# A change to a kernel

A Trainium2 kernel in raw Bass. Each change is traced through the code before it is run; then its result is given, and at the end why.

## The inputs

From the reference program:

~~~python
kernel_name = 'mk_decoder_preln_d4_seqx_r4_610c40'
~~~

The reference program's inputs, by name, type and shape:

~~~text
x: float32 [8, 256, 256]
ctx_1024: float32 [8, 256, 256]
mask_Bx1xSxS2_ik0: int32 [8, 1, 256, 256]
mask_Bx1xS2_ik0: int32 [8, 1, 256]
mask_BxS2_bk1: bool [8, 256]
L0_attn_in_proj_w: float32 [4864, 256]
L0_attn_in_proj_b: float32 [4864]
L0_attn_conv_w: float32 [2304, 4]
L0_attn_dt_bias: float32 [32]
L0_attn_A_log: float32 [32]
L0_attn_L: float32 [32, 15]
L0_attn_D: float32 [32]
L0_attn_norm_w: float32 [2048]
L0_attn_out_proj_w: float32 [256, 2048]
L0_attn_out_proj_b: float32 [256]
L0_xattn_Wq: float32 [256, 256]
L0_xattn_bq: float32 [256]
L0_xattn_Wk: float32 [256, 256]
L0_xattn_bk: float32 [256]
L0_xattn_Wv: float32 [256, 256]
L0_xattn_bv: float32 [256]
L0_xattn_Wo: float32 [256, 256]
L0_xattn_bo: float32 [256]
L0_ffn_gate_w: float32 [8, 256]
L0_ffn_gate_b: float32 [8]
L0_ffn_w1: float32 [8, 256, 256]
L0_ffn_b1: float32 [8, 256]
L0_ffn_w3: float32 [8, 256, 256]
L0_ffn_b3: float32 [8, 256]
L0_ffn_w2: float32 [8, 256, 256]
L0_ffn_b2: float32 [8, 256]
L0_ffn_ws1: float32 [512, 256]
L0_ffn_bs1: float32 [512]
L0_ffn_ws3: float32 [512, 256]
L0_ffn_bs3: float32 [512]
L0_ffn_ws2: float32 [256, 512]
L0_ffn_bs2: float32 [256]
L1_attn_Wq: float32 [256, 256]
L1_attn_Wk: float32 [256, 256]
L1_attn_Wv: float32 [256, 256]
L1_attn_Wo: float32 [256, 256]
L1_attn_bo: float32 [256]
L1_attn_w: float32 [16]
L1_attn_v: float32 [16]
L1_xattn_Wv: float32 [256, 256]
L1_xattn_Wk: float32 [256, 256]
L1_xattn_Wq: float32 [256, 256]
L1_xattn_Wo: float32 [256, 256]
L1_xattn_bo: float32 [256]
L1_ffn_w_gate: float32 [768, 256]
L1_ffn_w_up: float32 [768, 256]
L1_ffn_w_down: float32 [256, 768]
L2_attn_A: float32 [64]
L2_attn_B: float32 [64, 256]
L2_attn_C: float32 [256, 64]
L2_attn_D: float32 [256]
L2_attn_log_dt: float32 [256]
L2_ffn_switch_w: float32 [256, 8]
L2_ffn_switch_b: float32 [8]
L2_ffn_w1: float32 [8, 256, 1024]
L2_ffn_b1: float32 [8, 1024]
L2_ffn_w2: float32 [8, 1024, 256]
L2_ffn_b2: float32 [8, 256]
L3_attn_Wq: float32 [256, 256]
L3_attn_bq: float32 [256]
L3_attn_Wk: float32 [256, 256]
L3_attn_bk: float32 [256]
L3_attn_Wv: float32 [256, 256]
L3_attn_bv: float32 [256]
L3_attn_gamma: float32 [256]
L3_attn_beta: float32 [256]
L3_xattn_Wq: float32 [256, 512]
L3_xattn_Wkv: float32 [256, 1024]
L3_xattn_Wo: float32 [512, 256]
L3_xattn_ln_x_g: float32 [256]
L3_xattn_ln_x_b: float32 [256]
L3_xattn_ln_l_g: float32 [256]
L3_xattn_ln_l_b: float32 [256]
L3_xattn_ln_o_g: float32 [256]
L3_xattn_ln_o_b: float32 [256]
L3_ffn_gate_w: float32 [8, 256]
L3_ffn_we_gate: float32 [8, 256, 256]
L3_ffn_we_up: float32 [8, 256, 256]
L3_ffn_we_down: float32 [8, 256, 256]
L3_ffn_ws_gate: float32 [512, 256]
L3_ffn_ws_up: float32 [512, 256]
L3_ffn_ws_down: float32 [256, 512]
~~~

## The kernel

This version passes the check below. Parts that the changes do not touch are left out, as marked.

~~~python
from contextlib import ExitStack
import numpy as np
import concourse.bass as bass
from concourse import mybir
P = 128
B, T, D = 8, 256, 256
N = B * T
NT = N // P
KD = D // P
TB = T // P
BLK = 512
NBLK = N // BLK
# ... lines 13 to 19 left out
AX = mybir.AxisListType
ROWS = 4
# ... lines 22 to 35 left out
class Ring:
    def __init__(self, sig, name, bufs):
        self.filled, self.emptied, self.bufs = sig(name + "_filled"), sig(name + "_emptied"), bufs
        self.n_in = self.n_out = 0
    def claim(self, eng):
        if self.n_in >= len(self.bufs):
            eng.wait_ge(self.emptied, self.n_in - len(self.bufs) + 1)
        self.n_in += 1
        return self.bufs[(self.n_in - 1) % len(self.bufs)]
    def fill(self, ins):
        ins.then_inc(self.filled, 1)
    def take(self, eng):
        self.n_out += 1
        eng.wait_ge(self.filled, self.n_out)
        return self.bufs[(self.n_out - 1) % len(self.bufs)]
    def empty(self, ins):
        ins.then_inc(self.emptied, 1)
# ... lines 53 to 59 left out
class Core:
    def __init__(self, nc, ctx, dram):
# ... lines 62 to 66 left out
        self.xT = sb("x_feat", [P, KD, N])
        self.ident = sb("ident", [P, P])
        self.banks = [ctx.enter_context(nc.psum_tensor(f"bank{i}", [P, BLK], F32)) for i in range(8)]
# ... lines 70 to 72 left out
        nc, sig = self.nc, Signals(self.nc, tag)
# ... lines 74 to 89 left out
    sig = Signals(nc, tag)
# ... lines 91 to 110 left out
    sig = Signals(nc, tag)
# ... lines 112 to 172 left out
def mixture(c, tag, n_routed, n_shared, M, gated, top, biases, renorm=False, capacity=None, parts=1, per_turn=2):
# ... lines 174 to 179 left out
    with ExitStack() as stack:
# ... lines 181 to 348 left out
        sig = Signals(nc, tag + "_ex")
        steps = [(i, n) for i in range(per_turn) for n in range(NBLK)]
        passes = ((0, 0), (0, 1), (1, 0))
        def turn(group, more):
            n_split = per_turn if more else per_turn - 1
            with nc.Block() as block:
# ... lines 355 to 400 left out
                def _(act):
                    if biases:
                        act.wait_ge(sig("bias_t"), 1)
                    for s, (i, n) in enumerate(steps):
                        for m in range(M):
                            q = s * M + m
                            if q >= 2:
                                act.wait_ge(lin_ring.emptied if gated else sig("hl"), q - 1)
                            bank = up_ring.take(act)
                            up_ring.empty(nc.scalar.activation((silu if gated else h)[q % 2][:], bank[:], act_fn,
                                                               bias=bias_t[:, 0, i, m:m + 1] if biases else 0.0))
# ... lines 412 to 426 left out
                def _(dve):
                    if biases:
                        nc.vector.tensor_copy(bias_t[:], b_all[:, :, bass.ts(group, per_turn), :]).then_inc(sig("bias_t"), 1)
                        dve.wait_ge(sig("bias_t"), 1)
                    nc.vector.tensor_copy(comb_t[:], comb[:, bass.ts(group, per_turn), :]).then_inc(sig("comb_t"), 1)
                    dve.wait_ge(sig("comb_t"), 1)
                    def high(s):
                        i, n = steps[s]
                        for m in range(M):
                            q = s * M + m
                            if gated:
                                dve.wait_ge(up_ring.emptied, q + 1)
# ... lines 439 to 444 left out
                                dve.wait_ge(lin_ring.emptied, q + 1)
                            else:
                                dve.wait_ge(up_ring.emptied, q + 1)
# ... lines 448 to 450 left out
                    def add_out(s):
                        i, n = steps[s]
                        for half in range(2):
                            bank = out_ring.take(dve)
                            if s and half == 0:
                                dve.wait_ge(out_ring.emptied, 2 * s)
# ... lines 457 to 478 left out
def softmax_attention(c, tag, H, rows, MQ, KT, DV, kind, scale, norm=None):
    nc, w = c.nc, c.dram
    NK, C = KT * P, H * DV
    causal = kind == "decay"
    twins = 2 if rows == 16 else 1
    DS = DV * twins
    HT = P // DS
    KC = C // P
    if causal:
        items = [(h, [(0, 0, P), (1, P, 2 * P)]) for h in range(H)]
    elif NK == T:
        items = [(h, [(0, 0, NK), (1, NK, NK)]) for h in range(H)]
    else:
        items = [(h, [(t, 0, NK)]) for h in range(H) for t in range(TB)]
    n, S = len(items), len(items[0][1])
    W = sum(nk for _, _, nk in items[0][1])
    LAG = 4 + twins
    BEHIND = LAG - 2 - causal
    with ExitStack() as stack:
        sb = c.tiles(stack, tag)
        xb = [sb(f"xb{i}", [P, KD, T]) for i in range(2)]
        cb = [sb(f"cb{i}", [P, KD, T]) for i in range(2)]
        qT = [sb(f"qT{i}", [P, MQ, T]) for i in range(2)]
        kT = [sb(f"kT{i}", [P, twins * MQ, NK]) for i in range(2)]
        v = [sb(f"v{i}", [P, KT, twins * C]) for i in range(2)]
        s_sb = [sb(f"s{i}", [P, W]) for i in range(4)]
        p_sb = [sb(f"p{i}", [P, W]) for i in range(LAG)]
        pT = [sb(f"pT{i}", [P, W]) for i in range(3)]
        nmax = [sb(f"nmax{i}", [P, n, S]) for i in range(2)]
        rsum = [sb(f"rsum{i}", [P, n, S]) for i in range(2)]
        bias = [sb(f"bias{i}", [P, TB if kind == "pairs" else 1, NK]) for i in range(2)]
# ... lines 510 to 512 left out
        cT = sb("cT", [P, KC, T])
# ... lines 514 to 529 left out
        if kind == "decay":
            rhat = sb("rhat", [P, H, 3 * P])
            dist = sb("dist", [P, 3 * P])
            future = sb("future", [P, P])
# ... lines 534 to 538 left out
        if kind == "decay":
            sig = Signals(nc, tag + "_rh")
            with nc.Block() as block:
                @block.vector
                def _(dve):
                    ch = Chain(dve, sig("dve_chain"))
                    for h in range(H):
                        nc.vector.tensor_scalar(rhat[:, h, P:], dist[:, P:], wh[:, h:h + 1], -1.0, ALU.mult, ALU.mult).then_inc(sig("minus_wr"), 1)
                    dve.wait_ge(sig("exped"), 1)
                    nc.vector.tensor_scalar(ev[:], ev[:], 1.0, scale, ALU.add, ALU.mult).then_inc(sig("numerator"), 1)
                    for h in range(H):
                        dve.wait_ge(sig("exped"), h + 2)
                        ch.link(nc.vector.tensor_scalar(rhat[:, h, P:], rhat[:, h, P:], 1.0, None, ALU.add))
                        nc.vector.reciprocal(rhat[:, h, P:], rhat[:, h, P:]).then_inc(sig("inverse"), 1)
                @block.scalar
                def _(act):
                    nc.scalar.activation(ev[:], vh[:], ACT.Exp).then_inc(sig("exped"), 1)
                    for h in range(H):
                        act.wait_ge(sig("minus_wr"), h + 1)
                        nc.scalar.activation(rhat[:, h, P:], rhat[:, h, P:], ACT.Exp, bias=vh[:, h:h + 1]).then_inc(sig("exped"), 1)
                @block.gpsimd
                def _(pool):
                    pool.wait_ge(sig("numerator"), 1)
                    for h in range(H):
                        pool.wait_ge(sig("inverse"), h + 1)
                        by = lambda k: ev[:, h:h + 1].to_broadcast([P, k])
                        nc.gpsimd.tensor_tensor(rhat[:, h, 0:P], rhat[:, h, 2 * P:], by(P), ALU.mult).then_inc(sig("first_tile"), 1)
                        pool.wait_ge(sig("first_tile"), h + 1)
                        nc.gpsimd.tensor_tensor(rhat[:, h, P:], rhat[:, h, P:], by(2 * P), ALU.mult)
            sig.clear()
            sig.close()
        if twins == 2:
            sig = Signals(nc, tag + "_z")
            with nc.Block() as block:
                @block.gpsimd
                def _(pool):
                    for v_ in v:
                        nc.gpsimd.memset(v_[:], 0.0)
            sig.clear()
            sig.close()
        sig = Signals(nc, tag)
        with nc.Fori(0, B // ROWS) as turn:
            with nc.Block() as block:
                s_ring = Ring(sig, "s", c.banks[0:3])
                t_ring = Ring(sig, "t", c.banks[3:5])
                acc = c.banks[5:7]
                out_bank = c.banks[7]
                row_of = lambda r: turn * ROWS + r
# ... lines 587 to 604 stand in the diff
                def parts(h):
                    p0 = h // twins * twins * rows
                    return p0 // P, h % twins * MQ + p0 // P, slice(p0 % P, p0 % P + twins * rows)
                @block.sync
                def _(sp):
                    for r in range(ROWS if kind != "decay" else 0):
                        if r >= 2:
                            sp.wait_ge(sig("bias"), r - 1)
                        if kind == "pairs":
                            sp.dma_start(mask[r % 2][:], w["mask_pairs"][row_of(r)]).then_inc(sig(f"mask{r % 2}"), 16)
                        if kind == "latent":
                            sp.dma_start(mask[r % 2][:, 0, :], w["mask_bool"][row_of(r)].to_broadcast([P, T])).then_inc(sig(f"mask{r % 2}"), 16)
                @block.tensor
                def _(pe):
                    def project(r):
                        pe.wait_ge(sig("sliced_x"), r + 1)
                        pe.wait_ge(sig("sliced_c"), r + 1)
                        for i in range(0, MQ, 2):
                            bank = t_ring.claim(pe)
                            for m in range(i, i + 2):
                                for k in range(KD):
                                    last = nc.tensor.matmul(bank[:, (m - i) * T:(m - i + 1) * T], wq[:, k, m * P:(m + 1) * P],
                                                            xb[r % 2][:, k, :], start=(k == 0), stop=(k == KD - 1))
                            t_ring.fill(last)
                        for i in range(0, MQ * (NK // T), 2):
                            bank = s_ring.claim(pe)
                            for j in (i, i + 1):
                                m, part = j % MQ, j // MQ
                                src = source(part * TB, r)[0]
                                for k in range(KD):
                                    last = nc.tensor.matmul(bank[:, (j - i) * T:(j - i + 1) * T], wk[:, k, m * P:(m + 1) * P],
                                                            src[:, k, :], start=(k == 0), stop=(k == KD - 1))
                            s_ring.fill(last)
                        for i in range(KT):
                            bank = t_ring.claim(pe)
                            src, j = source(i, r)
                            for k in range(KD):
# ... lines 642 to 681 stand in the diff
                        pe.wait_ge(sig("cT"), TB * (r + 1))
                        for t in range(TB):
                            for k in range(KC):
# ... lines 685 to 696 stand in the diff
                        for i in range(KT):
                            bank = t_ring.take(act)
                            for e in range(twins):
# ... lines 700 to 720 stand in the diff
                            act.wait_ge(sig("projected"), r)
# ... lines 722 to 732 stand in the diff
                        for i, (h, segs) in enumerate(items):
                            g = r * n + i
                            pool.wait_ge(sig("reciprocal"), g + 1)
                            if len({nk for _, _, nk in segs}) == 1:
                                both = p_sb[g % LAG][:].rearrange("p (e s) -> p e s", e=S)
                                last = nc.gpsimd.tensor_tensor(both, both, rsum[r % 2][:, i, :].unsqueeze(2).to_broadcast([P, S, NK]), ALU.mult)
                            else:
                                for e, (t, at, nk) in enumerate(segs):
                                    one = p_sb[g % LAG][:, at:at + nk]
                                    last = nc.gpsimd.tensor_tensor(one, one, rsum[r % 2][:, i, e:e + 1].to_broadcast([P, nk]), ALU.mult)
                            last.then_inc(sig("divided"), 1)
                @block.vector
# ... lines 745 to 753 stand in the diff
                        if kind == "pairs":
                            ch.link(vec.tensor_scalar(b_[:], m_[:], 0.0, -1.0, ALU.not_equal, ALU.add))
                            vec.tensor_scalar(b_[:], b_[:], 1e20 * scale, None, ALU.mult).then_inc(sig("bias"), 1)
                            dve.wait_ge(sig("bias"), r + 1)
                        if kind == "latent":
                            vec.memset(b_[:, :, T:NK], 0.0)
                            ch.link(vec.tensor_scalar(b_[:, :, 0:T], m_[:], 0.0, -1.0, ALU.not_equal, ALU.add))
                            vec.tensor_scalar(b_[:, :, 0:T], b_[:, :, 0:T], 3e38, None, ALU.mult).then_inc(sig("bias"), 1)
                            dve.wait_ge(sig("bias"), r + 1)
                        for i in range(0, MQ * (NK // T), 2):
                            bank = s_ring.take(dve)
                            m, part = i % MQ, i // MQ
                            feats = bank[:].rearrange("p (m t) -> p m t", m=2)
                            if twins == 1:
                                last = vec.tensor_copy(kT[r % 2][:, m:m + 2, part * T:(part + 1) * T], feats)
                            else:
                                for e in range(2):
# ... lines 771 to 823 stand in the diff
                        if r:
                            dve.wait_ge(sig("added"), r)
                        proj = out_bank[:].rearrange("p (t d) -> p t d", t=TB)
                        rowwise = lambda a: a[:].unsqueeze(1).to_broadcast([P, TB, D])
                        if kind == "latent":
                            for t in range(TB):
                                last = vec.bn_stats(stats[:, t, :], proj[:, t, :])
# ... lines 831 to 836 left out
                            ch.link(vec.reciprocal(rstd[:, :, 2], rstd[:, :, 1]))
                            for t in range(TB):
                                last = vec.tensor_scalar(y[:, t, :], proj[:, t, :], mv[:, t, 0:1], rstd[:, t, 2:3], ALU.subtract, ALU.mult)
                            last.then_inc(sig("out_read"), 1)
                            dve.wait_ge(sig("out_read"), r + 1)
                            ch.link(vec.tensor_tensor(y[:], y[:], rowwise(og), ALU.mult))
                            ch.link(vec.tensor_tensor(y[:], y[:], rowwise(ob), ALU.add))
                        else:
# ... lines 845 to 852 stand in the diff
    softmax_attention(c, "L1a", 16, 16, 2, 2, 16, "decay", 0.25)
def layer1_xattn(c):
    softmax_attention(c, "L1x", 16, 16, 2, 2, 16, "pairs", 0.25)
def layer2_xattn(c):
    nc, w = c.nc, c.dram
    normalise(c, "n2x", c.x, dstT=c.xT)
    with ExitStack() as stack:
        sb = c.tiles(stack, "L2x")
        xb, cb, v = ([sb(f"{n}{i}", [P, TB, D]) for i in range(k)] for n, k in (("xb", 3), ("cb", 2), ("v", 3)))
        mask = [sb(f"mask{i}", [P, T], I32) for i in range(2)]
        bias = [sb(f"bias{i}", [P, T]) for i in range(2)]
        scores, prob, probT = ([sb(f"{n}{i}", [P, T]) for i in range(3)] for n in ("scores", "prob", "probT"))
        nmax, rsum = sb("nmax", [P, TB * ROWS]), sb("rsum", [P, TB * ROWS])
        y = [sb(f"y{i}", [P, D]) for i in range(2)]
        sig = Signals(nc, "L2x")
        with nc.Fori(0, B // ROWS) as turn:
            with nc.Block() as block:
                s_ring = Ring(sig, "s", c.banks[0:3])
                t_ring = Ring(sig, "t", c.banks[3:5])
                o_ring = Ring(sig, "o", c.banks[5:8])
                row_of = lambda r: turn * ROWS + r
                items = [(r, t) for r in range(ROWS) for t in range(TB)]
                n = len(items)
                @block.sync
                def _(sp):
                    for r in range(ROWS):
                        if r >= 2:
                            sp.wait_ge(sig("bias"), r - 1)
                        sp.dma_start(mask[r % 2][:], w["mask_keys"][row_of(r)].to_broadcast([P, T])).then_inc(sig(f"mask{r % 2}"), 16)
                @block.tensor
                def _(pe):
                    for i in range(n + 3):
                        if i < n:
                            r, t = items[i]
                            pe.wait_ge(sig("sliced_x"), r + 1)
                            pe.wait_ge(sig("sliced_c"), r + 1)
                            bank = s_ring.claim(pe)
                            for k in range(KD):
                                last = nc.tensor.matmul(bank[:, 0:T], xb[r % 3][:, k, t * P:(t + 1) * P], cb[r % 2][:, k, :],
                                                        start=(k == 0), stop=(k == KD - 1))
                            s_ring.fill(last)
                        if 2 <= i < n + 2:
                            j = i - 2
                            bank = t_ring.claim(pe)
                            pe.wait_ge(sig("exp"), j + 1)
                            for k in range(TB):
                                last = nc.tensor.transpose(bank[:, k * P:(k + 1) * P], prob[j % 3][:, k * P:(k + 1) * P], c.ident[:])
                            t_ring.fill(last)
                        if i >= 3:
                            j = i - 3
                            bank = o_ring.claim(pe)
                            pe.wait_ge(t_ring.emptied, j + 1)
                            pe.wait_ge(sig("sliced_v"), items[j][0] + 1)
# ... lines 906 to 910 left out
                def _(act):
                    def slice_row(r):
                        if r >= 3:
                            act.wait_ge(o_ring.filled, TB * (r - 2))
                        nc.scalar.activation(xb[r % 3][:], c.xT[:, :, bass.ts(row_of(r), T)], ACT.Copy).then_inc(sig("sliced_x"), 1)
                        nc.scalar.activation(v[r % 3][:], c.ctx[:, bass.ts(row_of(r), TB), :], ACT.Copy).then_inc(sig("sliced_v"), 1)
                    slice_row(0)
                    for i in range(n + 1):
                        if i % TB == 0 and i // TB + 1 < ROWS:
                            slice_row(i // TB + 1)
                        if i < n:
                            act.wait_ge(sig("max"), i + 1)
                            nc.scalar.activation(prob[i % 3][:], scores[i % 3][:], ACT.Exp, bias=nmax[:, i:i + 1],
                                                 accum_out=rsum[:, i:i + 1]).then_inc(sig("exp"), 1)
# ... lines 925 to 931 left out
                def _(dve):
                    ch = Chain(dve, sig("dve_chain"))
                    vec = nc.vector
                    def add(i):
# ... lines 936 to 939 left out
                        dve.wait_ge(o_ring.emptied, i + 1)
                        xr = c.x[:, bass.ts(row_of(r) * TB + t, 1), :].rearrange("p a d -> p (a d)")
                        vec.tensor_tensor(xr, xr, y[i % 2][:], ALU.add).then_inc(sig("added"), 1)
                    for i, (r, t) in enumerate(items):
                        if t == 0:
                            if r >= 2:
                                dve.wait_ge(s_ring.filled, TB * (r - 1))
                            vec.tensor_copy(cb[r % 2][:], c.ctxT[:, :, bass.ts(row_of(r), T)]).then_inc(sig("sliced_c"), 1)
                            dve.wait_ge(sig(f"mask{r % 2}"), 16 * (r // 2 + 1))
                            vec.tensor_scalar(bias[r % 2][:], mask[r % 2][:], -1e9, None, ALU.mult).then_inc(sig("bias"), 1)
                            dve.wait_ge(sig("bias"), r + 1)
                        bank = s_ring.take(dve)
                        if i >= 3:
                            dve.wait_ge(sig("exp"), i - 2)
                        s_ring.empty(vec.scalar_tensor_tensor(out=scores[i % 3][:], in0=bank[:, 0:T], scalar=1.0 / 16.0, in1=bias[r % 2][:],
                                                              op0=ALU.mult, op1=ALU.add))
                        dve.wait_ge(s_ring.emptied, i + 1)
                        vec.tensor_reduce(nmax[:, i:i + 1], scores[i % 3][:], AX.X, ALU.max, negate=True).then_inc(sig("max"), 1)
# ... lines 958 to 977 left out
def layer1_ffn(c):
# ... lines 979 to 982 left out
    with ExitStack() as stack:
# ... lines 984 to 988 left out
        def scale_of(ch, vec, t, factor=None):
# ... lines 990 to 998 left out
        def quantise(ch, vec, a, t, low=True):
# ... lines 1000 to 1003 left out
        with ExitStack() as inner:
# ... lines 1005 to 1009 left out
            with nc.Block() as block:
# ... lines 1011 to 1034 left out
                def _(pool):
                    pool.wait_ge(sig("x_max"), 1)
                    nc.gpsimd.partition_all_reduce(s["x"][:, 0:1], s["x"][:, 0:1], P, bass.bass_isa.ReduceOp.max).then_inc(sig("x_all"), 1)
# ... lines 1038 to 1060 left out
        sig = Signals(nc, "L1f_u")
# ... lines 1062 to 1171 left out
        sig = Signals(nc, "L1f_d")
# ... lines 1173 to 1197 left out
def layer2_attn(c):
    nc, w = c.nc, c.dram
    L, S = 64, 64
    START = (L - 1) // 2
    PAD = L - START - 1
    W = PAD + T + START + 1
    ON_TENSOR, ON_VECTOR, ON_GPSIMD = (list(range(*r)) for r in ((0, 20), (20, 49), (49, L)))
    with ExitStack() as stack:
# ... lines 1206 to 1252 left out
        acc = sb("acc", [P, KD, B, T])
# ... lines 1254 to 1256 left out
        sig = Signals(nc, "L2a")
# ... lines 1258 to 1328 left out
def layer3_attn(c):
    nc, w = c.nc, c.dram
    H, DH = 16, 16
    with ExitStack() as stack:
# ... lines 1333 to 1349 left out
        sig = Signals(nc, "L3a")
        with nc.Fori(0, B // 2) as turn:
            with nc.Block() as block:
# ... lines 1353 to 1370 left out
                def _(pe):
                    for r in range(2):
                        xb = xb_r[r]
# ... lines 1374 to 1475 left out
def layer0_xattn(c):
    nc, w = c.nc, c.dram
    H, DH, NA, LAG = 16, 16, 4, 2
    with ExitStack() as stack:
# ... lines 1480 to 1482 left out
        causal = sb("causal", [P, 3 * P])
        ones, twin = sb("ones", [P, P]), sb("twin", [P, 2])
        xb, cb = ([sb(f"{n}{i}", [P, KD, T]) for i in range(2)] for n in ("xb", "cb"))
# ... lines 1486 to 1492 left out
        cT, y = sb("cT", [P, KD, T]), sb("y", [P, TB, D])
# ... lines 1494 to 1498 left out
        sig = Signals(nc, "L0x_z")
# ... lines 1500 to 1505 left out
        sig = Signals(nc, "L0x")
        with nc.Fori(0, B // ROWS) as turn:
            with nc.Block() as block:
                s_ring = Ring(sig, "s", c.banks[0:3])
                t_ring = Ring(sig, "t", c.banks[3:5])
                acc, out_bank = c.banks[5:7], c.banks[7]
                row_of = lambda r: turn * ROWS + r
                stages = []
# ... lines 1514 to 1516 left out
                s_at = lambda r: r * (H + 1) + 1
                @block.tensor
                def _(pe):
                    mm = nc.tensor.matmul
                    def project(r):
                        pe.wait_ge(sig("sliced"), 2 * (r + 1))
                        for ring, weights, src in ((t_ring, wq, xb[r % 2]), (s_ring, wv, cb[r % 2])):
                            bank = ring.claim(pe)
                            for m in range(KD):
                                for kd in range(KD):
                                    last = mm(bank[:, m * T:(m + 1) * T], weights[:, kd, m * P:(m + 1) * P], src[:, kd, :],
                                              start=(kd == 0), stop=(kd == KD - 1))
                            ring.fill(last)
                        bank = t_ring.claim(pe)
                        for t in range(TB):
                            for kd in range(KD):
                                last = mm(bank[:, t * D:(t + 1) * D], cb[r % 2][:, kd, t * P:(t + 1) * P], wk[:, kd, :],
                                          start=(kd == 0), stop=(kd == KD - 1))
                        t_ring.fill(last)
                    def attend(r):
                        q_, v_, k_, k2_ = q[r % 2], v[r % 2], k[r % 2], k2[r % 2]
                        pe.wait_ge(sig("q"), r + 1)
                        pe.wait_ge(s_ring.emptied, s_at(r))
                        for i in range(H + LAG):
                            if i < H:
                                bank = s_ring.claim(pe)
                                m, e, ps = i // 8, i % 2, slice(32 * (i % 8 // 2), 32 * (i % 8 // 2) + 32)
# ... lines 1544 to 1568 left out
                    def output(r):
                        if r:
                            pe.wait_ge(sig("out_read"), r)
                        pe.wait_ge(sig("cT"), TB * (r + 1))
                        for t in range(TB):
                            for kd in range(KD):
                                last = mm(out_bank[:, t * D:(t + 1) * D], cT[:, kd, t * P:(t + 1) * P], wo[:, kd, :],
                                          start=(kd == 0), stop=(kd == KD - 1))
                        last.then_inc(sig("projected"), 1)
# ... lines 1578 to 1601 left out
                def _(dve):
# ... lines 1603 to 1605 left out
                    def project(r):
                        bank = t_ring.take(dve)
                        if r:
                            dve.wait_ge(sig("q"), r)
                        for m in range(KD):
                            cols = slice(m * T, (m + 1) * T)
                            vec.tensor_scalar(eq[:, m, :], bank[:, cols], bq[:, m:m + 1], 0.0, ALU.add, ALU.min)
                            last = vec.tensor_scalar(rq[:, m, :], bank[:, cols], bq[:, m:m + 1], 0.0, ALU.add, ALU.max)
                        t_ring.empty(last)
                        dve.wait_ge(t_ring.emptied, t_ring.n_out)
                        vec.sem_inc(sig("q_raw"), 1)
                        bank = s_ring.take(dve)
                        for m in range(KD):
                            for e in range(2):
                                last = vec.tensor_scalar(v[r % 2][:, e, m, :], bank[:, m * T:(m + 1) * T], bv[:, m:m + 1], twin[:, e:e + 1],
                                                         ALU.add, ALU.mult)
                        s_ring.empty(last)
                        bank = t_ring.take(dve)
                        t_ring.empty(vec.tensor_tensor(rk[:], bank[:].rearrange("p (t d) -> p t d", t=TB), wide(bk), ALU.add))
                        dve.wait_ge(t_ring.emptied, t_ring.n_out)
                        vec.sem_inc(sig("k_raw"), 1)
                        vec.tensor_scalar(ek[:], rk[:], 0.0, None, ALU.min).then_inc(sig("k_min"), 1)
                        dve.wait_ge(sig("exp"), 2 * (r + 1))
                        flat = lambda a: a[:].rearrange("p t d -> p (t d)")
                        vec.scalar_tensor_tensor(out=flat(k[r % 2]), in0=flat(rk), scalar=0.0, in1=flat(ek),
                                                 op0=ALU.max, op1=ALU.add).then_inc(sig("k"), 1)
                    def attend(r):
                        for h in range(H):
                            bank = s_ring.take(dve)
                            g = r * H + h
                            if g >= NA:
                                dve.wait_ge(sig("weighted"), g - NA + 1)
                            s_ring.empty(vec.tensor_tensor(att[g % NA][:], bank[:, 0:3 * P], causal[:], ALU.mult))
                            if h == 3:
                                bank, d = t_ring.take(dve), den[r % 2]
                                t_ring.empty(vec.tensor_tensor(d[:], q[r % 2][:], bank[:].rearrange("p (m t) -> p m t", m=KD), ALU.mult))
                                dve.wait_ge(t_ring.emptied, t_ring.n_out)
                                vec.tensor_scalar(d[:], d[:], 1e-6, None, ALU.add).then_inc(sig("den"), 1)
                                dve.wait_ge(sig("den"), r + 1)
                            if 4 <= h < 4 + KD:
                                d = den[r % 2][:, h - 4, :]
                                vec.reciprocal(d, d).then_inc(sig("inverse"), 1)
                    def output(r):
                        dve.wait_ge(sig("inverse"), KD * (r + 1))
                        dve.wait_ge(sig("weighted"), H * (r + 1))
                        for t in range(TB):
                            ts = slice(t * P, (t + 1) * P)
                            vec.tensor_tensor(cT[:, :, ts], acc[t][:, 0:D].rearrange("p (m t) -> p m t", m=KD), den[r % 2][:, :, ts],
                                              ALU.mult).then_inc(sig("cT"), 1)
                        dve.wait_ge(sig("projected"), r + 1)
                        if r:
                            dve.wait_ge(sig("added"), r)
                        vec.tensor_tensor(y[:], out_bank[:].rearrange("p (t d) -> p t d", t=TB), wide(bo), ALU.add).then_inc(sig("out_read"), 1)
                        dve.wait_ge(sig("out_read"), r + 1)
                        xr = c.x[:, bass.ts(row_of(r), TB), :]
                        vec.tensor_tensor(xr, xr, y[:], ALU.add).then_inc(sig("added"), 1)
# ... lines 1662 to 1665 left out
def layer0_attn(c):
    nc, w = c.nc, c.dram
    H, HD, DI, KC = 32, 64, 2048, 4
# ... lines 1669 to 1674 left out
    with ExitStack() as stack:
# ... lines 1676 to 1695 left out
        xb = sb("xb", [P, KD, T])
# ... lines 1697 to 1715 left out
        sig = Signals(nc, "L0a_c")
# ... lines 1717 to 1735 left out
        sig = Signals(nc, "L0a")
        with nc.Fori(0, B) as b:
            with nc.Block() as block:
# ... lines 1739 to 1747 left out
                def _(pe):
                    mm, tp = nc.tensor.matmul, nc.tensor.transpose
                    def project(p):
                        bank = ra.claim(pe)
                        for j in range(2):
                            for k in range(KD):
                                last = mm(bank[:, j * T:(j + 1) * T], wx[:, k, (2 * p + j) * P:(2 * p + j + 1) * P], xb[:, k, :],
                                          start=(k == 0), stop=(k == KD - 1))
                        ra.fill(last)
# ... lines 1757 to 1842 left out
                def _(act):
# ... lines 1844 to 1866 left out
                    for i in range(2):
                        for m in range(0, MH, 2):
                            bank = ra.take(act)
                            for j in range(2):
                                last = a(pre[:, i, m + j, :], bank[:, j * T:(j + 1) * T], ACT.Identity, bias=bd[:, i, m + j:m + j + 1],
                                         scale=lcol[:, m + j:m + j + 1] if i == 0 else 1.0)
# ... lines 1873 to 2201 left out
        sig = Signals(nc, "last")
# ... lines 2203 to 2220 left out
~~~

## The check

Each version is built for the chip and then run in the instruction-level simulator with its race detector on. The run must end, and the outputs must be finite and agree with the reference within bounds. A version can fail by a data race, a semaphore race, a deadlock, NaN or inf, wrong values, a read of memory that it has not written, or a refusal by the build. The simulator fills memory that was never written with NaN and refuses most reads of bytes that still belong to an earlier tile.

## Change 1, to the kernel above

~~~diff
--- before.py
+++ after.py
@@ -587,18 +587,14 @@
                 q_banks = MQ // 2
                 k_banks = MQ * (NK // T) // 2
                 v_banks = KT
-                stages = []
-                for r in range(ROWS):
-                    stages += [("project", r)] if r == 0 else []
-                    stages += [("attend", r)] + ([("project", r + 1)] if r + 1 < ROWS else []) + [("output", r)]
-                def counts(project, attend, output):
-                    before, at = 0, {}
-                    for stage in stages:
-                        at[stage] = before
-                        before += {"project": project, "attend": attend, "output": output}[stage[0]]
-                    return at
-                t_at = counts(q_banks + v_banks, n, 0)
-                s_at = counts(k_banks, n, 0)
+                total = ROWS * n
+                t_bufs = q_banks + v_banks
+                def t_projection(r):
+                    return max(0, r * n - LAG) + t_bufs * r
+                def t_item(g):
+                    return g + t_bufs * min(ROWS, (g + LAG) // n + 1)
+                def s_item(g):
+                    return g + k_banks * (g // n + 1)
                 def source(i, r):
                     x_, c_ = xb[r % 2], cb[r % 2]
                     return (c_, i) if kind == "pairs" else (x_, i) if kind == "decay" else ((c_, i) if i < TB else (x_, i - TB))
@@ -642,40 +638,6 @@
                                 last = nc.tensor.matmul(bank[:, 0:C], src[:, k, j * P:(j + 1) * P], wv[:, k, :],
                                                         start=(k == 0), stop=(k == KD - 1))
                             t_ring.fill(last)
-                    def attend(r):
-                        qT_, kT_, v_ = qT[r % 2], kT[r % 2], v[r % 2]
-                        pe.wait_ge(t_ring.emptied, t_at["project", r] + q_banks)
-                        pe.wait_ge(s_ring.emptied, s_at["project", r] + k_banks)
-                        for i in range(n + LAG + 1):
-                            if i < n:
-                                h, segs = items[i]
-                                m, mk, ps = parts(h)
-                                bank = s_ring.claim(pe)
-                                for t, at, nk in segs:
-                                    last = nc.tensor.matmul(bank[:, at:at + nk], qT_[ps, m, t * P:(t + 1) * P], kT_[ps, mk, 0:nk],
-                                                            start=True, stop=True)
-                                s_ring.fill(last)
-                            if LAG <= i < n + LAG:
-                                j = i - LAG
-                                bank = t_ring.claim(pe)
-                                pe.wait_ge(sig("divided"), r * n + j + 1)
-                                for b in range(W // P):
-                                    last = nc.tensor.transpose(bank[:, b * P:(b + 1) * P], p_sb[(r * n + j) % LAG][:, b * P:(b + 1) * P], c.ident[:])
-                                t_ring.fill(last)
-                            if i > LAG:
-                                j = i - LAG - 1
-                                h, segs = items[j]
-                                if j == 0 and r:
-                                    pe.wait_ge(sig("cT"), TB * r)
-                                pe.wait_ge(t_ring.emptied, t_at["attend", r] + j + 1)
-                                e, u = h % twins, h // twins
-                                rows_out, tile = slice(u % HT * DS, (u % HT + 1) * DS), u // HT
-                                for t, at, nk in segs:
-                                    for kt in range(nk // P):
-                                        last = nc.tensor.matmul(acc[t][rows_out, tile * P:(tile + 1) * P], v_[:, kt, e * C + u * DS:e * C + (u + 1) * DS],
-                                                                pT[(r * n + j) % 3][:, at + kt * P:at + (kt + 1) * P],
-                                                                start=(e == 0 and kt == 0), stop=(e == twins - 1 and kt == nk // P - 1))
-                                last.then_inc(sig("weighted"), 1)
                     def output(r):
                         if r:
                             pe.wait_ge(sig("out_read"), r)
@@ -685,12 +647,52 @@
                                 last = nc.tensor.matmul(out_bank[:, t * D:(t + 1) * D], cT[:, k, t * P:(t + 1) * P], wo[:, k, :],
                                                         start=(k == 0), stop=(k == KC - 1))
                         last.then_inc(sig("projected"), 1)
-                    for stage, r in stages:
-                        {"project": project, "attend": attend, "output": output}[stage](r)
+                    for g in range(total + LAG + 1):
+                        if g < total:
+                            r, i = divmod(g, n)
+                            if i == 0:
+                                project(r)
+                                pe.wait_ge(t_ring.emptied, t_projection(r) + q_banks)
+                                pe.wait_ge(s_ring.emptied, s_item(g))
+                            h, segs = items[i]
+                            m, mk, ps = parts(h)
+                            bank = s_ring.claim(pe)
+                            for t, at, nk in segs:
+                                last = nc.tensor.matmul(bank[:, at:at + nk], qT[r % 2][ps, m, t * P:(t + 1) * P], kT[r % 2][ps, mk, 0:nk],
+                                                        start=True, stop=True)
+                            s_ring.fill(last)
+                        if LAG <= g < total + LAG:
+                            j = g - LAG
+                            bank = t_ring.claim(pe)
+                            pe.wait_ge(sig("divided"), j + 1)
+                            for b in range(W // P):
+                                last = nc.tensor.transpose(bank[:, b * P:(b + 1) * P], p_sb[j % LAG][:, b * P:(b + 1) * P], c.ident[:])
+                            t_ring.fill(last)
+                        r, i = divmod(g - LAG - 2, n)
+                        if r >= 1 and i == 0 and r <= ROWS - 1:
+                            output(r - 1)
+                        if g > LAG:
+                            j = g - LAG - 1
+                            r, i = divmod(j, n)
+                            h, segs = items[i]
+                            if i == 0 and r:
+                                pe.wait_ge(sig("cT"), TB * r)
+                            pe.wait_ge(t_ring.emptied, t_item(j) + 1)
+                            e, u = h % twins, h // twins
+                            rows_out, tile = slice(u % HT * DS, (u % HT + 1) * DS), u // HT
+                            for t, at, nk in segs:
+                                for kt in range(nk // P):
+                                    last = nc.tensor.matmul(acc[t][rows_out, tile * P:(tile + 1) * P],
+                                                            v[r % 2][:, kt, e * C + u * DS:e * C + (u + 1) * DS],
+                                                            pT[j % 3][:, at + kt * P:at + (kt + 1) * P],
+                                                            start=(e == 0 and kt == 0), stop=(e == twins - 1 and kt == nk // P - 1))
+                            last.then_inc(sig("weighted"), 1)
+                    output(ROWS - 1)
                 @block.scalar
                 def _(act):
+                    def slice_x(r):
+                        nc.scalar.activation(xb[r % 2][:], c.xT[:, :, bass.ts(row_of(r), T)], ACT.Copy).then_inc(sig("sliced_x"), 1)
                     def project(r):
-                        nc.scalar.activation(xb[r % 2][:], c.xT[:, :, bass.ts(row_of(r), T)], ACT.Copy).then_inc(sig("sliced_x"), 1)
                         for i in range(0, MQ, 2):
                             bank = t_ring.take(act)
                             t_ring.empty(nc.scalar.activation(qT[r % 2][:, i:i + 2, :], bank[:].rearrange("p (m t) -> p m t", m=2), ACT.Copy))
@@ -700,21 +702,6 @@
                                 own = lambda a: a.rearrange("p (u e d) -> p u e d", e=twins, d=DV)[:, :, e, :]
                                 last = nc.scalar.activation(own(v[r % 2][:, i, e * C:(e + 1) * C]), own(bank[:, 0:C]), ACT.Copy)
                             t_ring.empty(last)
-                    def attend(r):
-                        for i in range(n + BEHIND):
-                            if i < n:
-                                g = r * n + i
-                                act.wait_ge(sig("max"), g + 1)
-                                for e, (t, at, nk) in enumerate(items[i][1]):
-                                    nc.scalar.activation(p_sb[g % LAG][:, at:at + nk], s_sb[g % 4][:, at:at + nk], ACT.Exp,
-                                                         bias=nmax[r % 2][:, i, e:e + 1],
-                                                         accum_out=rsum[r % 2][:, i, e:e + 1]).then_inc(sig("exp"), 1)
-                            if i >= BEHIND:
-                                g = r * n + i - BEHIND
-                                if g >= 3:
-                                    act.wait_ge(sig("weighted"), g - 2)
-                                bank = t_ring.take(act)
-                                t_ring.empty(nc.scalar.activation(pT[g % 3][:], bank[:, 0:W], ACT.Copy))
                     def output(r):
                         act.wait_ge(sig("weighted"), (r + 1) * n)
                         if r:
@@ -722,11 +709,36 @@
                         for t in range(TB):
                             nc.scalar.activation(cT[:, :, t * P:(t + 1) * P], acc[t][:, 0:C].rearrange("p (k t) -> p k t", k=KC),
                                                  ACT.Copy).then_inc(sig("cT"), 1)
+                    def root(r):
                         if kind == "latent":
                             act.wait_ge(sig("var_eps"), r + 1)
                             nc.scalar.activation(rstd[:, :, 1], rstd[:, :, 0], ACT.Sqrt).then_inc(sig("std"), 1)
-                    for stage, r in stages:
-                        {"project": project, "attend": attend, "output": output}[stage](r)
+                    slice_x(0)
+                    project(0)
+                    for g in range(total + BEHIND):
+                        r, i = divmod(g, n)
+                        if i == 2 and r + 1 < ROWS:
+                            slice_x(r + 1)
+                        if i == BEHIND + 2 and r and g < total:
+                            output(r - 1)
+                        if i == LAG + 2 and r and g < total:
+                            root(r - 1)
+                        if g < total:
+                            act.wait_ge(sig("max"), g + 1)
+                            for e, (t, at, nk) in enumerate(items[i][1]):
+                                nc.scalar.activation(p_sb[g % LAG][:, at:at + nk], s_sb[g % 4][:, at:at + nk], ACT.Exp,
+                                                     bias=nmax[r % 2][:, i, e:e + 1],
+                                                     accum_out=rsum[r % 2][:, i, e:e + 1]).then_inc(sig("exp"), 1)
+                        if g >= BEHIND:
+                            j = g - BEHIND
+                            if (j + LAG) % n == 0 and (j + LAG) // n < ROWS:
+                                project((j + LAG) // n)
+                            if j >= 3:
+                                act.wait_ge(sig("weighted"), j - 2)
+                            bank = t_ring.take(act)
+                            t_ring.empty(nc.scalar.activation(pT[j % 3][:], bank[:, 0:W], ACT.Copy))
+                    output(ROWS - 1)
+                    root(ROWS - 1)
                 @block.gpsimd
                 def _(pool):
                     for r in range(ROWS):
@@ -745,9 +757,10 @@
                 def _(dve):
                     ch = Chain(dve, sig("dve_chain"))
                     vec = nc.vector
-                    def project(r):
+                    def slice_c(r):
                         src = c.ctxn if kind == "latent" else c.ctxT
                         vec.tensor_copy(cb[r % 2][:], src[:, :, bass.ts(row_of(r), T)]).then_inc(sig("sliced_c"), 1)
+                    def project(r):
                         if kind != "decay":
                             dve.wait_ge(sig(f"mask{r % 2}"), 16 * (r // 2 + 1))
                         b_, m_ = bias[r % 2], mask[r % 2] if kind != "decay" else None
@@ -771,53 +784,43 @@
                                     last = vec.tensor_scalar(kT[r % 2][:, e * MQ + m:e * MQ + m + 2, part * T:(part + 1) * T], feats,
                                                              twin[:, e:e + 1], None, ALU.mult)
                             s_ring.empty(last)
-                    def attend(r):
-                        def scale_mask(i):
-                            h, g = items[i][0], r * n + i
-                            bank = s_ring.take(dve)
-                            if g >= 4:
-                                dve.wait_ge(sig("exp"), S * (g - 3))
-                            s = s_sb[g % 4]
-                            if causal:
-                                ins = vec.scalar_tensor_tensor(out=s[:], in0=bank[:, 0:W], scalar=0.0, in1=rhat[:, h, :],
-                                                               op0=ALU.max, op1=ALU.mult)
-                            else:
-                                ins = vec.scalar_tensor_tensor(out=s[:], in0=bank[:, 0:W], scalar=scale,
-                                                               in1=bias[r % 2][:].rearrange("p t s -> p (t s)"), op0=ALU.mult, op1=ALU.add)
-                            s_ring.empty(ins)
-                        def hide_future(i):
-                            dve.wait_ge(s_ring.emptied, s_at["attend", r] + i + 1)
-                            s = s_sb[(r * n + i) % 4]
-                            for at in (0, 2 * P):
-                                last = vec.tensor_tensor(s[:, at:at + P], s[:, at:at + P], future[:], ALU.add)
-                            last.then_inc(sig("hidden"), 1)
-                        def maximum(i):
-                            g = r * n + i
-                            if causal:
-                                dve.wait_ge(sig("hidden"), g + 1)
-                            else:
-                                dve.wait_ge(s_ring.emptied, s_at["attend", r] + i + 1)
-                            s, nm = s_sb[g % 4], nmax[r % 2]
-                            if causal:
-                                for e, (t, at, nk) in enumerate(items[i][1]):
-                                    last = vec.tensor_reduce(nm[:, i, e:e + 1], s[:, at:at + nk], AX.X, ALU.max, negate=True)
-                            else:
-                                last = vec.tensor_reduce(nm[:, i, :], s[:].rearrange("p (e s) -> p e s", e=S), AX.X, ALU.max, negate=True)
-                            last.then_inc(sig("max"), 1)
-                        def reciprocal(i):
-                            dve.wait_ge(sig("exp"), S * (r * n + i + 1))
-                            rs = rsum[r % 2][:, i, :]
-                            vec.reciprocal(rs, rs).then_inc(sig("reciprocal"), 1)
-                        scale_mask(0)
-                        for i in range(n + causal + 2):
-                            if i >= causal + 2:
-                                reciprocal(i - causal - 2)
-                            if i + 1 < n:
-                                scale_mask(i + 1)
-                            if causal and i < n:
-                                hide_future(i)
-                            if causal <= i < n + causal:
-                                maximum(i - causal)
+                    def scale_mask(g):
+                        r, i = divmod(g, n)
+                        bank = s_ring.take(dve)
+                        if g >= 4:
+                            dve.wait_ge(sig("exp"), S * (g - 3))
+                        s = s_sb[g % 4]
+                        if causal:
+                            ins = vec.scalar_tensor_tensor(out=s[:], in0=bank[:, 0:W], scalar=0.0, in1=rhat[:, items[i][0], :],
+                                                           op0=ALU.max, op1=ALU.mult)
+                        else:
+                            ins = vec.scalar_tensor_tensor(out=s[:], in0=bank[:, 0:W], scalar=scale,
+                                                           in1=bias[r % 2][:].rearrange("p t s -> p (t s)"), op0=ALU.mult, op1=ALU.add)
+                        s_ring.empty(ins)
+                    def hide_future(g):
+                        dve.wait_ge(s_ring.emptied, s_item(g) + 1)
+                        s = s_sb[g % 4]
+                        for at in (0, 2 * P):
+                            last = vec.tensor_tensor(s[:, at:at + P], s[:, at:at + P], future[:], ALU.add)
+                        last.then_inc(sig("hidden"), 1)
+                    def maximum(g):
+                        r, i = divmod(g, n)
+                        if causal:
+                            dve.wait_ge(sig("hidden"), g + 1)
+                        else:
+                            dve.wait_ge(s_ring.emptied, s_item(g) + 1)
+                        s, nm = s_sb[g % 4], nmax[r % 2]
+                        if causal:
+                            for e, (t, at, nk) in enumerate(items[i][1]):
+                                last = vec.tensor_reduce(nm[:, i, e:e + 1], s[:, at:at + nk], AX.X, ALU.max, negate=True)
+                        else:
+                            last = vec.tensor_reduce(nm[:, i, :], s[:].rearrange("p (e s) -> p e s", e=S), AX.X, ALU.max, negate=True)
+                        last.then_inc(sig("max"), 1)
+                    def reciprocal(g):
+                        r, i = divmod(g, n)
+                        dve.wait_ge(sig("exp"), S * (g + 1))
+                        rs = rsum[r % 2][:, i, :]
+                        vec.reciprocal(rs, rs).then_inc(sig("reciprocal"), 1)
                     def output(r):
                         xr = c.x[:, bass.ts(row_of(r), TB), :]
                         dve.wait_ge(sig("projected"), r + 1)
@@ -845,8 +848,26 @@
                             vec.tensor_tensor(y[:], proj, rowwise(bo), ALU.add).then_inc(sig("out_read"), 1)
                             dve.wait_ge(sig("out_read"), r + 1)
                         vec.tensor_tensor(xr, xr, y[:], ALU.add).then_inc(sig("added"), 1)
-                    for stage, r in stages:
-                        {"project": project, "attend": attend, "output": output}[stage](r)
+                    slice_c(0)
+                    project(0)
+                    scale_mask(0)
+                    for g in range(total + causal + 2):
+                        r, i = divmod(g, n)
+                        if i == 2 and r + 1 < ROWS:
+                            slice_c(r + 1)
+                        if i == LAG + 3 and r and g < total:
+                            output(r - 1)
+                        if g >= causal + 2:
+                            reciprocal(g - causal - 2)
+                        if g + 1 < total:
+                            if i == n - 1:
+                                project(r + 1)
+                            scale_mask(g + 1)
+                        if causal and g < total:
+                            hide_future(g)
+                        if causal <= g < total + causal:
+                            maximum(g - causal)
+                    output(ROWS - 1)
             sig.clear()
         sig.close()
 def layer1_attn(c):
~~~

### Trace

1. Hunks in order.
- Counts: `t_at`/`s_at` become `t_projection`, `t_item`, `s_item`; `total = ROWS * n`.
- PE: `attend` is replaced by one loop over g in 0..total+LAG. It touches s_ring (banks 0-2), t_ring (3-4), acc (5-6), out_bank (7), qT, kT, v, p_sb and pT.
- ACT: `slice_x` is split from `project`, `root` from `output`, and one loop touches xb, qT, v, p_sb, rsum, pT, cT, rstd.
- DVE: `slice_c` is split off, `scale_mask`, `hide_future`, `maximum` and `reciprocal` take the global g, and the final loop places `project` and `output`.
- Pool and sync keep their loops.

2. Sizes. "decay": twins=2, LAG=6, causal=1, BEHIND=3, n=16, S=2, W=384, t_bufs=1+2=3, k_banks=1. "pairs": LAG=6, BEHIND=4, W=512. "latent": its call is left out. With twins 1 it has LAG=5, BEHIND=3, and if KT=4 and MQ=2, t_bufs=5, k_banks=2. total=4n.

3. Do the count formulas match PE order? `project(r)` runs at g=rn, before the transpose of j=rn-LAG. For r=1, decay, the transposes already claimed are j=0..9, ten of them, plus 3 projection banks: 13. `t_projection(1)` = 10+3 = 13. Item 9: 9+3*min(4, 15//16+1) = 12, correct. Item 10: 10+3*2 = 16, after slots 13..15, correct. Item 63: 63+3*min(4, 69//16+1=5) = 75, the last of 64+12 slots. For s_ring, item 16 has 16+1*2 = 18: items 0..15, K0, K1 precede it. The formulas agree.

4. Do the consumers take in that order? ACT at j tests `(j + LAG) % n == 0`: j=10 gives `project(1)` and then item 10, as on PE. j=26 and j=42 give rows 2 and 3; j=58 gives 4, excluded by `< ROWS`. DVE at i=15 runs `project(r + 1)` then `scale_mask(g + 1)`, so K1 is taken between 15 and 16. Both orders match.

5. Can the row boundary deadlock in decay? ACT iteration 13 does exp(13), then `project(1)` waits for PE at g=16. PE reaches there with items up to 9 transposed; ACT took item 9 at iteration 12, so the q claim finds its bank free. The K claim needs s item 13 emptied: `scale_mask(13)` waits for exp of items 0..9, done. The v claims follow ACT's own empties. Score 16 then waits for `s_item(16)` = 18 empties. DVE at g=15 supplies them: `scale_mask(15)` needed exp through 11, `reciprocal(12)` needs exp(12), both done; K1 is filled. PE continues.

6. Does ACT iteration 14 continue? exp(14) needs max(14), issued at DVE g=15 after `scale_mask(16)`. That needs score 16, which needs qT from ACT iteration 13, done. exp(15) needs DVE g=16 with `scale_mask(17)`: score 17 sits at PE g=17, and ACT's take of item 11 at iteration 14 already required PE g=17's transpose. Its claim needs only item 15 emptied. No cycle.

7. Pairs: `project(1)` falls at ACT iteration 14, after exp(14), whose max needs `scale_mask(15)` only. exp(15) needs `scale_mask(16)`, hence qT, written one iteration earlier. Latent: j=11 at iteration 14; two K claims need items 13 and 14 emptied, hence exp through 10. These move.

8. Is acc safe across rows? ACT `output(0)` at g=21 waits `sig("weighted")` 16, set by PE g=22. ACT already took item 17 at iteration 20, whose transpose is PE g=23, past AV 15. AV 16 at PE g=23 waits `sig("cT")` 2, which ACT g=21 gives without needing more from PE. Thus neither bank is written while it is read. In pairs ACT `output(0)` is at g=22 with item 17 taken at 21: the same order.

9. out_bank and cT. PE `output(0)` is at g=24, after cT 2; DVE `output(0)` at i=9, g=25, waits projected 1. DVE had taken score 25 before that, which PE issues after `output(0)`. PE `output(1)` at g=40 waits out_read 1. ACT `output(1)` at g=37 waits projected 1 before overwriting cT. Row 3 is closed by the trailing calls: weighted 64, cT 8, projected 4.

10. Latent root: ACT `root(0)` at g=n+7 waits var_eps from DVE `output(0)` at g=n+8. DVE must first do `reciprocal(n+5)` at its g=n+7 and `scale_mask(n+8)`, needing exp(n+4); ACT has exp through n+6. maximum(n+7) needs no exp. PE g=n+8 has its transpose input, as ACT took j=n+3 at n+6. DVE reaches the output and root is served. This requires n > 8, since `i == LAG + 3` is 8; the latent call is not printed, so n is not decided here.

11. Buffer reuse. p_sb[g % LAG]: before exp(g), ACT has taken items through g-1-BEHIND, that is g-4 or later than g-LAG, so the transpose has finished. pT[j % 3]: `sig("weighted")` j-2 covers j-3. s_sb: exp through g-4. rsum of two rows back: its Pool read precedes divided, then the transpose and ACT's take. nmax is ordered by exp.

12. Slices and projections. `slice_x(2)` writes xb[0] at ACT g=18; its readers in `project(0)` preceded score 17, and max(17) was awaited; matmuls complete in program order, as the Trainium skill's TensorE page states. `slice_c(2)` at DVE g=18 follows the take of score 18. v[r % 2] in ACT `project(r)`: AV of row r-2 ends at PE g=(r-1)n+LAG, earlier than the fill from g=rn. kT[(r+1) % 2] is written after DVE took every score of row r, beyond row r-1. qT follows likewise. Bias of row r+1 goes to the other buffer from row r's, and its old reader is on DVE itself, several instructions earlier.

13. Are DVE read-after-writes waited? `hide_future(g)` waits `s_item(g) + 1`: g=15 gives 17 empties, item 15 being slot 16. The later K1 and 16 only raise it. `maximum` in causal waits hidden g+1; non-causal waits the empties. All increments of each count come from one engine.

14. Ends: DVE runs g to total+causal+1, so the last reciprocal is total-1; ACT's last j is 63; PE's last AV at g=70 is j=63. Negative `divmod(g - LAG - 2, n)` yields r=-1, rejected by `r >= 1`. No operand form or allocation changes.

15. Weighing: no fault follows from the printed lines. The riskiest access is the overwrite of acc by row r+1's weighted sums while ACT copies row r, closed by `pe.wait_ge(sig("cT"), TB * r)`. The remaining doubt is n in the unprinted latent call. The forecast is a pass.

Verdict before the run: it passes the check (chance of passing: 85 in 100).

### Result

The version passed the check.

## Why change 1 passed

A near version deadlocked:

~~~text
DeadlockException: Deadlock detected!
simulate(): machine quiescent with 24 timeline(s) still parked — deadlock:
  core 0 I-5674: parked on SemWait { wait: SyncWait { sync_type: semaphore, id: 243, ant_name: Some("L1a_cT"), wait_mode: sem_ge_imm, wait_value: Some(2), wait_reg: None }, receive_overhead_ns: 12 }
  core 0 I-6445: parked on SemWait { wait: SyncWait { sync_type: semaphore, id: 237, ant_name: Some("L1a_t_filled"), wait_mode: sem_ge_imm, wait_value: Some(25), wait_reg: None }, receive_overhead_ns: 8 }
[cut]
~~~

From that version to this one:

~~~diff
--- before.py
+++ after.py
@@ -720,5 +720,5 @@
                         if i == 2 and r + 1 < ROWS:
                             slice_x(r + 1)
-                        if i == LAG and r and g < total:
+                        if i == BEHIND + 2 and r and g < total:
                             output(r - 1)
                         if i == LAG + 2 and r and g < total:
~~~

The weakest place is the loop between PE and ACT at a row boundary. In "decay", LAG is 6 and BEHIND is 3. At g=23 PE fills the transpose of item 17, then stops before weighted sum 16 at `pe.wait_ge(sig("cT"), TB * r)`, value 2. Item 18 is transposed only at g=24. ACT must therefore reach `output(0)` having taken no item beyond 17.

`if i == BEHIND + 2 and r and g < total:` does this. ACT enters `output(0)` at g=21, and iteration 20 took j=17.

The near version used `i == LAG`, so g=22. Iteration 21 first had to take item 18. That is slot 18+3*2=24 counted from 0, so the wait is for 25 fills: the message's `L1a_t_filled` at 25 (I-6445). PE's wait is `L1a_cT` at 2 (I-5674). Each wait needs the other's later instruction.

In "pairs" LAG and BEHIND+2 are both 6, and with twins 1 and no causal both are 5, so the edit moves only the decay call. The deciding rule comes from the code: each engine's program order plus these waits. The message confirms it.

The trace in hindsight. The forecast was right. Step 8 decided it: ACT at g=21 has taken item 17, whose transpose PE issues before the cT wait; it also checked pairs.

Step 11 is false for pairs: "that is g-4" holds for BEHIND 3 only. With BEHIND 4 it is g-5, still later than g-6, so p_sb stays safe.

Step 7's "j=11 at iteration 14" for latent guesses n=16, and steps 2 and 7 guess KT and MQ; that call is left out, as step 10 admits of n. Step 12 closes the bias reuse with "several instructions earlier", which is not a wait; the `s_ring.emptied` wait in `maximum` covers it, since only the non-causal kinds use bias. The result settles the latent doubt for the simulator only; nothing here was run on a chip.

To carry over. When per-row stages are merged into one software-pipelined loop, compute for each engine the last ring slot it must take before the boundary stage, and check that the producer fills that slot before it waits on that stage. Repeat it for each LAG and BEHIND pair.
